# Moving the input maxima, the SiLU result and the gated product out of SBUF scratch and into the PSUM banks the matmuls have finished with

A Trainium2 kernel in raw Bass, reviewed for correctness before it was run.

## The reference

~~~python
import numpy as np
import jax
import jax.numpy as jnp
def _softmax(x, axis=-1):
    return jax.nn.softmax(x, axis=axis)
def _gelu(x):
    return jax.nn.gelu(x, approximate=True)
def _silu(x):
    return jax.nn.silu(x)
def _sigmoid(x):
    return jax.nn.sigmoid(x)
def _layernorm(x, axis=-1, eps=1e-05):
    m = jnp.mean(x, axis=axis, keepdims=True)
    v = jnp.var(x, axis=axis, keepdims=True)
    return (x - m) / jnp.sqrt(v + eps)
def _scatter_add(tgt, idx, src, axis=0):
    return tgt.at[idx].add(src)
def _segment_sum(src, seg, n):
    return jax.ops.segment_sum(src, seg, n)
kernel_name = 'mk_adaln_ffn_d1_seqx_r8_a66c99'
def setup_inputs(seed: int=0):
    np.random.seed(seed)
    _w = jnp.asarray
    def _rec_inputs():
        import jax
        import jax.numpy as jnp
        _rk = jax.random.key(seed)
        x = -7.109e-05 + 0.9999 * jax.random.normal(jax.random.fold_in(_rk, 1), (64, 32, 512), jnp.float32)
        _lenS = 32 - jax.random.randint(jax.random.fold_in(_rk, 7), (64,), 0, max(1, 32 // 4) + 1, jnp.int32)
        _lenS2 = 32 - jax.random.randint(jax.random.fold_in(_rk, 8), (64,), 0, max(1, 32 // 4) + 1, jnp.int32)
        itok_B_0_15 = jax.random.randint(jax.random.fold_in(_rk, 11), (64,), 0, 16, jnp.int32)
        return (x, itok_B_0_15)
    x, itok_B_0_15 = _rec_inputs()
    def _L0_cond_setup():
        import jax, jax.numpy as jnp
        import numpy as np
        B, C, T = (64, 32, 512)
        S, D = (16, 32)
        key = jax.random.key(seed)
        k1, k2, k3 = jax.random.split(key, 3)
        x = jax.random.normal(k1, (B, C, T), dtype=jnp.float32)
        condition = jax.random.randint(k2, (B,), 0, S, dtype=jnp.int64)
        bound = float(np.sqrt(6.0 / C))
        weights = jax.random.uniform(k3, (S, C, D), dtype=jnp.float32, minval=-bound, maxval=bound)
        return {'x': x, 'condition': condition, 'weights': weights}
    _L0_cond_all = _L0_cond_setup()
    _L0_cond_in = {k: v for k, v in _L0_cond_all.items() if k in ('weights',)}
    del _L0_cond_all
    def _L0_ffn_setup():
        import jax, jax.numpy as jnp
        import numpy as np
        H = 512
        I = 256
        SWIGLU_LIMIT = 10.0
        QMAX = 127.0
        def _quantize_weight(w):
            s = jnp.maximum(jnp.max(jnp.abs(w), axis=1) / QMAX, 1e-08)
            q = jnp.clip(jnp.round(w / s[:, None]), -QMAX, QMAX)
            return (q.astype(jnp.float32), s.astype(jnp.float32))
        def _dynamic_quant(x, inv_smooth):
            xs = x.astype(jnp.float32) * inv_smooth
            scale = jnp.maximum(jnp.max(jnp.abs(xs), axis=-1, keepdims=True) / QMAX, 1e-08)
            q = jnp.clip(jnp.round(xs / scale), -QMAX, QMAX)
            return (q, scale)
        def _quant_gemm(q, x_scale, w_q, w_scale):
            acc = q @ w_q.T
            return acc * x_scale * w_scale[None, :]
        key = jax.random.key(seed)
        ks = jax.random.split(key, 4)
        x = jax.random.normal(ks[0], (2, 512, H), dtype=jnp.float32)
        w_gate, s_wgate = _quantize_weight(jax.random.normal(ks[1], (I, H)) * 0.02)
        w_up, s_wup = _quantize_weight(jax.random.normal(ks[2], (I, H)) * 0.02)
        w_down, s_wdown = _quantize_weight(jax.random.normal(ks[3], (H, I)) * 0.02)
        inv_gate = jnp.ones((H,), jnp.float32)
        inv_up = jnp.ones((H,), jnp.float32)
        inv_inter = jnp.ones((I,), jnp.float32)
        return {'x': x, 'w_gate': w_gate, 's_wgate': s_wgate, 'w_up': w_up, 's_wup': s_wup, 'w_down': w_down, 's_wdown': s_wdown, 'inv_gate': inv_gate, 'inv_up': inv_up, 'inv_inter': inv_inter}
    _L0_ffn_all = _L0_ffn_setup()
    _L0_ffn_in = {k: v for k, v in _L0_ffn_all.items() if k in ('w_gate', 's_wgate', 'w_up', 's_wup', 'w_down', 's_wdown', 'inv_gate', 'inv_up', 'inv_inter')}
    del _L0_ffn_all
    return {'x': x, 'itok_B_0_15': itok_B_0_15, 'L0_cond_weights': _L0_cond_in['weights'], 'L0_ffn_w_gate': _L0_ffn_in['w_gate'], 'L0_ffn_s_wgate': _L0_ffn_in['s_wgate'], 'L0_ffn_w_up': _L0_ffn_in['w_up'], 'L0_ffn_s_wup': _L0_ffn_in['s_wup'], 'L0_ffn_w_down': _L0_ffn_in['w_down'], 'L0_ffn_s_wdown': _L0_ffn_in['s_wdown'], 'L0_ffn_inv_gate': _L0_ffn_in['inv_gate'], 'L0_ffn_inv_up': _L0_ffn_in['inv_up'], 'L0_ffn_inv_inter': _L0_ffn_in['inv_inter']}
def reference(x, itok_B_0_15, L0_cond_weights, L0_ffn_w_gate, L0_ffn_s_wgate, L0_ffn_w_up, L0_ffn_s_wup, L0_ffn_w_down, L0_ffn_s_wdown, L0_ffn_inv_gate, L0_ffn_inv_up, L0_ffn_inv_inter):
    import jax
    import jax.numpy as jnp
    def _L0_cond_ref(x, condition, weights):
        import jax, jax.numpy as jnp
        import numpy as np
        B, C, T = (64, 32, 512)
        S, D = (16, 32)
        W = weights[condition]
        return jnp.einsum('bct,bcd->bdt', x, W)
    def _L0_ffn_ref(x, w_gate, s_wgate, w_up, s_wup, w_down, s_wdown, inv_gate, inv_up, inv_inter):
        import jax, jax.numpy as jnp
        import numpy as np
        H = 512
        I = 256
        SWIGLU_LIMIT = 10.0
        QMAX = 127.0
        def _quantize_weight(w):
            s = jnp.maximum(jnp.max(jnp.abs(w), axis=1) / QMAX, 1e-08)
            q = jnp.clip(jnp.round(w / s[:, None]), -QMAX, QMAX)
            return (q.astype(jnp.float32), s.astype(jnp.float32))
        def _dynamic_quant(x, inv_smooth):
            xs = x.astype(jnp.float32) * inv_smooth
            scale = jnp.maximum(jnp.max(jnp.abs(xs), axis=-1, keepdims=True) / QMAX, 1e-08)
            q = jnp.clip(jnp.round(xs / scale), -QMAX, QMAX)
            return (q, scale)
        def _quant_gemm(q, x_scale, w_q, w_scale):
            acc = q @ w_q.T
            return acc * x_scale * w_scale[None, :]
        orig_shape = x.shape
        x_flat = x.reshape(-1, H).astype(jnp.bfloat16)
        qg, sg = _dynamic_quant(x_flat, inv_gate)
        qu, su = _dynamic_quant(x_flat, inv_up)
        gate_out = _quant_gemm(qg, sg, w_gate, s_wgate)
        up_out = _quant_gemm(qu, su, w_up, s_wup)
        inter = jax.nn.silu(gate_out) * up_out
        inter = jnp.clip(inter, -SWIGLU_LIMIT, SWIGLU_LIMIT).astype(jnp.bfloat16)
        qi, si = _dynamic_quant(inter, inv_inter)
        out = _quant_gemm(qi, si, w_down, s_wdown)
        return out.reshape(orig_shape)
    x = x + _L0_ffn_ref(_L0_cond_ref(x, itok_B_0_15, L0_cond_weights), L0_ffn_w_gate, L0_ffn_s_wgate, L0_ffn_w_up, L0_ffn_s_wup, L0_ffn_w_down, L0_ffn_s_wdown, L0_ffn_inv_gate, L0_ffn_inv_up, L0_ffn_inv_inter)
    return x
_drawn_inputs = setup_inputs
def setup_inputs(seed=0):
    import zlib
    import numpy as np
    out = dict(_drawn_inputs(seed))
    spreads = {'L0_ffn_inv_gate': (1.0, 0.6), 'L0_ffn_inv_up': (1.0, 0.6), 'L0_ffn_inv_inter': (1.0, 0.6)}
    factors = {'L0_ffn_s_wgate': 4.754, 'L0_ffn_s_wup': 5.421, 'L0_ffn_s_wdown': 5.045}
    for name, (base, spread) in spreads.items():
        noise = np.random.default_rng([zlib.crc32(name.encode()), seed]).standard_normal(out[name].shape)
        drawn = base * np.exp(spread * noise) if base else spread * noise
        out[name] = jnp.asarray(drawn.astype(out[name].dtype))
    for name, factor in factors.items():
        out[name] = (out[name] * factor).astype(out[name].dtype)
    return out
~~~

## The kernel before

This version passed the check below.

~~~python
import numpy as np
import concourse.bass as bass
from concourse import mybir
from contextlib import ExitStack
F32, BF16, F16, I32 = mybir.dt.float32, mybir.dt.bfloat16, mybir.dt.float16, mybir.dt.int32
ALU, ACT, AX = mybir.AluOpType, mybir.ActivationFunctionType, mybir.AxisListType
P = 128
QMAX, LEAST_SCALE, LIMIT = 127.0, 1e-8, 10.0
OFFSET = 1536
OFFSET_BITS = int(np.float16(OFFSET).view(np.uint16))
ROUND_TO_F16 = float(3 * 2 ** 22 + OFFSET_BITS)
def adaln_ffn(nc, x, token, mix_w, w_gate, s_gate, w_up, s_up, w_down, s_down, inv_gate, inv_up, inv_inter, out):
    B, C, T = x.shape
    S = mix_w.shape[0]
    I = w_gate.shape[0]
    PER = P // C
    TILES = B * C // P
    PARTS = 3
    MIX_HEAD, MIX_EARLY = 8, 3
    WARM_UP = 52
    SHARED = 1
    GPSIMD_MID = (0, 1, 2)
    X_HEAD = 4
    TC, IC = T // P, I // P
    x_rows = x.rearrange("b c t -> (b c) t")
    out_rows = out.rearrange("b c t -> (b c) t")
    picked_dram = nc.dram_tensor("picked_dram", [B, C * C], F32, kind="Internal").ap()
    ctx = ExitStack()
    with ctx:
        def sb(name, shape, dt):
            return ctx.enter_context(nc.sbuf_tensor(name, shape, dt))
        def pb(name, shape, dt):
            return ctx.enter_context(nc.psum_tensor(name, shape, dt))
        def sem(name):
            return ctx.enter_context(nc.semaphore(name))
        ident_f16 = sb("ident_f16", [P, P], F16)
        ident_bf16 = sb("ident_bf16", [P, P], BF16)
        tokens = sb("tokens", [B, 1], I32)
        token_row = sb("token_row", [1, B], I32)
        picked = sb("picked", [B, C * C], F32)
        mix_all = sb("mix_all", [P, TILES, P], F32)
        inv_in = sb("inv_in", [P, 2, T], F32)
        inv_mid = sb("inv_mid", [P, I], F32)
        s_in = sb("s_in", [P, 2, I], F32)
        s_out = sb("s_out", [P, T], F32)
        raw = [sb(f"raw{j}", [P, 3, 1024], F32) for j in range(PARTS)]
        w_t = [sb(f"w_t{j}", [P, 3, 1024], BF16) for j in range(PARTS)]
        ones = sb("ones", [P, 1], F32)
        rest = sb("rest", [P, 1024], F32)
        rest_sums = sb("rest_sums", [P, 2], F32)
        flag = sb("flag", [1, 1], F32)
        x_sb = sb("x_sb", [P, TILES * T], F32)
        mix = [sb(f"mix{p}", [P, P], F32) for p in range(2)] * 2
        y_bf = [sb(f"y_bf{p}", [P, T], BF16) for p in range(2)] * 2
        xs = [sb(f"xs{p}", [P, 2, T], F32) for p in range(2)] * 2
        amax = [sb(f"amax{p}", [P, 2], F32) for p in range(2)] * 2
        scale = [sb(f"scale{r}", [P, 2], F32) for r in range(4)]
        rscale = [sb(f"rscale{p}", [P, 2], F32) for p in range(2)] * 2
        q = [sb(f"q{p}", [P, 2, T], F32) for p in range(2)] * 2
        q_t = [sb(f"q_t{p}", [P, 2, TC, P], BF16) for p in range(2)] * 2
        gu = [sb(f"gu{p}", [P, 2, I], F32) for p in range(2)] * 2
        silu = [sb(f"silu{p}", [P, I], F32) for p in range(2)] * 2
        inter = [sb(f"inter{p}", [P, I], BF16) for p in range(2)] * 2
        clipped = [sb(f"clipped{p}", [P, I], BF16) for p in range(2)] * 2
        xm = [sb(f"xm{p}", [P, I], F32) for p in range(2)] * 2
        amax_m = [sb(f"amax_m{p}", [P, 1], F32) for p in range(2)] * 2
        scale_m = [sb(f"scale_m{p}", [P, 1], F32) for p in range(2)] * 2
        rscale_m = [sb(f"rscale_m{p}", [P, 1], F32) for p in range(2)] * 2
        qm = [sb(f"qm{p}", [P, I], F32) for p in range(2)] * 2
        qm_t = [sb(f"qm_t{p}", [P, IC, P], BF16) for p in range(2)] * 2
        ffn = [sb(f"ffn{p}", [P, T], F32) for p in range(2)] * 2
        res = [sb(f"res{p}", [P, T], F32) for p in range(2)] * 2
        y_ps = [pb(f"y_ps{p}", [P, T], F32) for p in range(2)] * 2
        qt_ps = [pb(f"qt_ps{p}", [P, 2, TC, P], F16) for p in range(2)] * 2
        gu_ps = [pb(f"gu_ps{p}", [P, 2, I], F32) for p in range(2)] * 2
        qmt_ps = pb("qmt_ps", [P, 2, 2 * IC, P], F16)
        o_ps = pb("o_ps", [P, T], F32)
        wt_ps = [gu_ps[0][:, :, :].rearrange("p a b -> p (a b)").bitcast(BF16),
                 gu_ps[1][:, :, :].rearrange("p a b -> p (a b)").bitcast(BF16),
                 o_ps[:, :].bitcast(BF16)]
        def f16_low(t):
            return t.bitcast(F16)[:, ::2]
        def bf16_top(t):
            return t.bitcast(BF16)[:, 1::2]
        def low_bits(t):
            return t.bitcast(mybir.dt.uint16)[:, ::2]
        token_in, consts_in, scales_in = sem("token_in"), sem("consts_in"), sem("scales_in")
        w_in = [sem(f"w_in{m}") for m in range(3)]
        ident_zero, ident_done, mix_zero = sem("ident_zero"), sem("ident_done"), sem("mix_zero")
        ones_done, rest_done, rest_total, flag_done = sem("ones_done"), sem("rest_done"), sem("rest_total"), sem("flag_done")
        left_done, wt_done, wt_out = sem("left_done"), sem("wt_done"), sem("wt_out")
        x_head = [sem(f"x_head{t}") for t in range(X_HEAD)]
        x_in = [sem(f"x_in{p}") for p in range(2)] * 2
        picked_in = sem("picked_in")
        row_in, picked_out, blocks_in = sem("row_in"), sem("picked_out"), sem("blocks_in")
        early_in = [sem(f"early_in{t}") for t in range(MIX_EARLY)]
        mix_in = [sem(f"mix_in{p}") for p in range(2)] * 2
        stored = [sem(f"stored{p}") for p in range(2)] * 2
        y_done, ybf_done, xs_done = sem("y_done"), sem("ybf_done"), sem("xs_done")
        xs_gate_done = sem("xs_gate_done")
        amax_done, scale_done, rscale_done = sem("amax_done"), sem("scale_done"), sem("rscale_done")
        qg_done, qu_done, qt_done, qt_out = sem("qg_done"), sem("qu_done"), sem("qt_done"), sem("qt_out")
        gu_done, gu_out, silu_done = sem("gu_done"), sem("gu_out"), sem("silu_done")
        inter_done, clip_done = sem("inter_done"), sem("clip_done")
        xm_done = [sem(f"xm_done{p}") for p in range(2)] * 2
        amaxm_done, scalem_done, rscalem_done = sem("amaxm_done"), sem("scalem_done"), sem("rscalem_done")
        qm_done, qmt_done, qmt_out = sem("qm_done"), sem("qmt_done"), sem("qmt_out")
        down_done, ffn_done, res_done = sem("down_done"), sem("ffn_done"), sem("res_done")
        last_res_done = sem("last_res_done")
        def exists(t):
            return not isinstance(t, int) or 0 <= t < TILES
        def reused(t):
            return not isinstance(t, int) or t >= 2
        def fills(t, p):
            return t - p % 2 + 2
        def run(stages, i, c, begun):
            for stage, lag in stages:
                if exists(i - lag) and not (isinstance(i, int) and i - lag < begun.get(stage, 0)):
                    stage(i - lag, (c - lag) % 4)
        def steps(engine, stages, begun, body=4):
            lags = [lag for _, lag in stages]
            first = max(lags) + 2
            last = TILES + min(lags)
            last -= last % 2
            first += (last - first) % body
            for i in range(min(lags), first):
                run(stages, i, i % 4, begun)
            with engine.Fori(0, (last - first) // body) as turn:
                for k in range(body):
                    run(stages, turn * body + (first + k), (first + k) % 4, begun)
            for i in range(last, TILES + max(lags)):
                run(stages, i, i % 4, begun)
        def load_head(queue, t):
            queue.dma_start(x_sb[:, t * T:(t + 1) * T], x_rows[t * P:(t + 1) * P, :]).then_inc(x_head[t], 16)
        def load_weights(queue, m, w):
            queue.dma_start(raw[0][:, m, :].rearrange("p (b k) -> p b k", k=w.shape[1]),
                            w.rearrange("(b p) k -> p b k", p=P)).then_inc(w_in[m], 16)
        def early_blocks(queue, tiles, batches):
            for t in tiles:
                for j in batches:
                    s = queue.value_load(token_row[0:1, t * PER + j:t * PER + j + 1], min_val=0, max_val=S - 1)
                    queue.dma_start(mix_all[j * C:(j + 1) * C, t, j * C:(j + 1) * C],
                                    mix_w[bass.ds(s, 1), :, :].rearrange("o c d -> (o c) d")
                                    ).then_inc(early_in[t], 16)
        block = ctx.enter_context(nc.Block())
        @block.sync
        def _(sp):
            def load(t, p):
                if not isinstance(t, int) or t >= X_HEAD + 2:
                    sp.wait_ge(y_done, t - 1)
                sp.dma_start(x_sb[:, bass.ds(t * T, T)], x_rows[bass.ds(t * P, P), :]).then_inc(x_in[p], 16)
            def load_mix(t, p):
                if isinstance(t, int) and t == MIX_HEAD:
                    sp.wait_ge(blocks_in, 16 * PER)
                if not isinstance(t, int) or t >= MIX_HEAD + 2:
                    sp.wait_ge(y_done, t - 1)
                sp.dma_start(mix[p][:, :], mix_all[:, bass.ds(t, 1), :].rearrange("p o r -> p (o r)")
                             ).then_inc(mix_in[p], 16)
            def store(t, p):
                if isinstance(t, int) and t == TILES - 1:
                    sp.wait_ge(last_res_done, 1)
                else:
                    sp.wait_ge(res_done, t + 1)
                sp.dma_start(out_rows[bass.ds(t * P, P), :], res[p][:, :]).then_inc(stored[p], 16)
            sp.dma_start(token_row[:, :], token.unsqueeze(0)).then_inc(row_in, 16)
            sp.dma_start(tokens[:, :], token.unsqueeze(1)).then_inc(token_in, 16)
            for t in range(2):
                load_head(sp, t)
            sp.wait_ge(row_in, 16)
            sp.wait_ge(mix_zero, 1)
            early_blocks(sp, range(0, 2), range(0, PER // 2))
            sp.wait_ge(picked_in, 16)
            sp.dma_start(picked_dram, picked[:, :]).then_inc(picked_out, 16)
            load_head(sp, 2)
            early_blocks(sp, range(2, MIX_EARLY), range(0, PER // 2))
            load_head(sp, 3)
            sp.wait_ge(picked_out, 16)
            sp.wait_ge(mix_zero, 2)
            for j in range(PER):
                sp.dma_start(mix_all[j * C:(j + 1) * C, MIX_EARLY:TILES, j * C:(j + 1) * C],
                             picked_dram.rearrange("(k j) (c d) -> j c k d", j=PER, c=C)[j, :, MIX_EARLY:TILES, :]
                             ).then_inc(blocks_in, 16)
            load_weights(sp, 2, w_down)
            for vector, dst in ((s_gate, s_in[:, 0, :]), (s_up, s_in[:, 1, :])):
                sp.dma_start(dst, vector.partition_broadcast(P)).then_inc(scales_in, 16)
            for vector, dst in ((inv_inter, inv_mid[:, :]), (s_down, s_out[:, :])):
                sp.dma_start(dst, vector.partition_broadcast(P)).then_inc(scales_in, 16)
            steps(sp, ((load, -2), (load_mix, -2), (store, 6)), {load: X_HEAD, load_mix: MIX_HEAD}, body=2)
            for p in range(2):
                sp.wait_ge(stored[p], 16 * (TILES // 2))
        @block.gpsimd
        def _(pool):
            def diagonal(n, ident):
                pool.wait_ge(ident_zero, n + 1)
                pool.affine_select(out=ident[:, :], in_=ident[:, :], compare_op=ALU.not_equal, fill=1.0,
                                   base=0, pattern=[[-1, P]], channel_multiplier=1).then_inc(ident_done, 1)
            diagonal(0, ident_bf16)
            pool.wait_ge(token_in, 16)
            pool.indirect_dma_start(picked[:, :], None, mix_w.rearrange("s c d -> s (c d)"),
                                    bass.IndirectOffsetOnAxis(ap=tokens[:, 0:1].bitcast(mybir.dt.uint32), axis=0)
                                    ).then_inc(picked_in, 16)
            load_weights(pool, 0, w_gate)
            pool.wait_ge(picked_in, 16)
            diagonal(1, ident_f16)
            load_weights(pool, 1, w_up)
            pool.wait_ge(consts_in, 32)
            def smooth(t, p):
                pool.wait_ge(ybf_done, t + 1)
                if reused(t):
                    pool.wait_ge(qg_done, t - 1)
                    pool.wait_ge(qu_done, t - 1)
                if isinstance(t, int) and t < SHARED:
                    nc.gpsimd.tensor_tensor(xs[p][:, 1, :], y_bf[p][:, :], inv_in[:, 1, :], ALU.mult).then_inc(xs_done, 1)
                else:
                    nc.gpsimd.tensor_tensor(xs[p][:, :, :], y_bf[p][:, :].unsqueeze(1).to_broadcast([P, 2, T]),
                                            inv_in[:, :, :], ALU.mult).then_inc(xs_done, 1)
            def residual(t, p):
                if isinstance(t, int) and t == TILES - 1:
                    return
                pool.wait_ge(ffn_done, t + 1)
                if reused(t):
                    pool.wait_ge(stored[p], 8 * fills(t - 2, p))
                nc.gpsimd.tensor_tensor(res[p][:, :], ffn[p][:, :], x_sb[:, bass.ds(t * T, T)],
                                        ALU.add).then_inc(res_done, 1)
            def smooth_mid(t, p):
                if p in GPSIMD_MID:
                    if isinstance(t, int) and t < 2:
                        pool.wait_ge(scales_in, 64)
                    pool.wait_ge(clip_done, t + 1)
                    if reused(t):
                        pool.wait_ge(qm_done, t - 1)
                    nc.gpsimd.tensor_tensor(xm[p][:, :], clipped[p][:, :], inv_mid[:, :],
                                            ALU.mult).then_inc(xm_done[p], 2)
            steps(pool, ((smooth, 0), (residual, 6), (smooth_mid, 3)), {})
        @block.scalar
        def _(act):
            act.preload_act_table(ACT.Silu)
            for vector, dst in ((inv_gate, inv_in[:, 0, :]), (inv_up, inv_in[:, 1, :])):
                act.dma_start(dst, vector.partition_broadcast(P)).then_inc(consts_in, 16)
            act.wait_ge(row_in, 16)
            act.wait_ge(mix_zero, 1)
            early_blocks(act, range(0, 2), range(PER // 2, PER))
            def y_out(t, p):
                act.wait_ge(y_done, t + 1)
                if reused(t):
                    act.wait_ge(xs_done, t - 1)
                    if isinstance(t, int) and t - 2 < SHARED:
                        act.wait_ge(xs_gate_done, t - 1)
                nc.scalar.activation(y_bf[p][:, :], y_ps[p][:, :], ACT.Copy).then_inc(ybf_done, 1)
            def weight_out(n):
                act.wait_ge(wt_done, n + 1)
                nc.scalar.activation(w_t[n // 3][:, n % 3, :], wt_ps[n % 3], ACT.Copy).then_inc(wt_out, 1)
            def quantise(m, done):
                def stage(t, p):
                    act.wait_ge(rscale_done, t + 1)
                    if reused(t):
                        act.wait_ge(qt_done, t - 1)
                    nc.scalar.activation(q[p][:, m, :], xs[p][:, m, :], ACT.Copy, bias=ROUND_TO_F16,
                                         scale=rscale[p][:, m:m + 1]).then_inc(done, 1)
                return stage
            def quantise_mid(t, p):
                act.wait_ge(rscalem_done, t + 1)
                if reused(t):
                    act.wait_ge(qmt_done, t - 1)
                nc.scalar.activation(qm[p][:, :], xm[p][:, :], ACT.Copy, bias=ROUND_TO_F16,
                                     scale=rscale_m[p][:, 0:1]).then_inc(qm_done, 1)
            def q_out(t, p):
                act.wait_ge(qt_done, t + 1)
                if reused(t):
                    act.wait_ge(gu_done, t - 1)
                nc.scalar.activation(q_t[p][:, :, :, :], qt_ps[p][:, :, :, :], ACT.Copy,
                                     bias=-float(OFFSET)).then_inc(qt_out, 1)
            def gate_silu(t, p):
                act.wait_ge(gu_out, t + 1)
                nc.scalar.activation(silu[p][:, :], gu[p][:, 0, :], ACT.Silu,
                                     scale=scale[p][:, 0:1]).then_inc(silu_done, 1)
            def qm_out(t, p):
                act.wait_ge(qmt_done, t + 1)
                if reused(t):
                    act.wait_ge(down_done, t - 1)
                nc.scalar.activation(qm_t[p][:, :, :], qmt_ps[:, p % 2, 0:IC, :], ACT.Copy,
                                     bias=-float(OFFSET)).then_inc(qmt_out, 1)
            quantise_gate, quantise_up = quantise(0, qg_done), quantise(1, qu_done)
            order = ((y_out, 0), (quantise_mid, 5), (q_out, 2), (gate_silu, 3), (quantise_up, 1),
                     (quantise_gate, 1), (qm_out, 5))
            y_out(0, 0)
            early_blocks(act, range(2, MIX_EARLY), range(PER // 2, PER))
            y_out(1, 1)
            weight_out(0)
            quantise_up(0, 0)
            weight_out(1)
            quantise_gate(0, 0)
            q_out(0, 0)
            y_out(2, 2)
            quantise_gate(1, 1)
            quantise_up(1, 1)
            weight_out(2)
            act.wait_ge(flag_done, 1)
            with act.If(act.value_load(flag[0:1, 0:1].bitcast(I32)) != 0):
                for n in range(3, 3 * PARTS):
                    weight_out(n)
            steps(act, order, {y_out: 3, quantise_up: 2, quantise_gate: 2, q_out: 1})
        @block.vector
        def _(dve):
            dve.memset(mix_all[:, 0:MIX_EARLY, :], 0.0).then_inc(mix_zero, 1)
            for ident in (ident_bf16, ident_f16):
                dve.memset(ident[:, :], 0.0).then_inc(ident_zero, 1)
            dve.memset(mix_all[:, MIX_EARLY:TILES, :], 0.0).then_inc(mix_zero, 1)
            dve.memset(ones[:, :], 1.0).then_inc(ones_done, 1)
            def smooth_gate(t, p):
                dve.wait_ge(ybf_done, t + 1)
                if t == 0:
                    dve.wait_ge(consts_in, 32)
                if reused(t):
                    dve.wait_ge(qg_done, t - 1)
                nc.vector.tensor_tensor(xs[p][:, 0, :], y_bf[p][:, :], inv_in[:, 0, :], ALU.mult).then_inc(xs_gate_done, 1)
            def amax_in(t, p):
                dve.wait_ge(xs_done, t + 1)
                if isinstance(t, int) and t < SHARED:
                    dve.wait_ge(xs_gate_done, t + 1)
                nc.vector.tensor_reduce(amax[p][:, :], xs[p][:, :, :], AX.X, ALU.max,
                                        apply_absolute_value=True).then_inc(amax_done, 1)
            def scale_in(t, p):
                dve.wait_ge(amax_done, t + 1)
                nc.vector.tensor_scalar(scale[p][:, :], amax[p][:, :], 1.0 / QMAX, LEAST_SCALE,
                                        ALU.mult, ALU.max).then_inc(scale_done, 1)
            def rscale_in(t, p):
                dve.wait_ge(scale_done, t + 1)
                nc.vector.reciprocal(rscale[p][:, :], scale[p][:, :]).then_inc(rscale_done, 1)
            def gate_up_out(t, p):
                dve.wait_ge(gu_done, t + 1)
                nc.vector.tensor_tensor(gu[p][:, :, :], gu_ps[p][:, :, :], s_in[:, :, :],
                                        ALU.mult).then_inc(gu_out, 1)
            def intermediate(t, p):
                dve.wait_ge(silu_done, t + 1)
                nc.vector.scalar_tensor_tensor(inter[p][:, :], gu[p][:, 1, :], scale[p][:, 1:2],
                                               silu[p][:, :], ALU.mult, ALU.mult).then_inc(inter_done, 1)
            def clip(t, p):
                dve.wait_ge(inter_done, t + 1)
                if reused(t) and (p + 2) % 4 in GPSIMD_MID:
                    dve.wait_ge(xm_done[p], fills(t - 2, p))
                nc.vector.tensor_scalar(clipped[p][:, :], inter[p][:, :], LIMIT, -LIMIT,
                                        ALU.min, ALU.max).then_inc(clip_done, 1)
            def smooth_mid(t, p):
                if p not in GPSIMD_MID:
                    dve.wait_ge(clip_done, t + 1)
                    if reused(t):
                        dve.wait_ge(qm_done, t - 1)
                    nc.vector.tensor_tensor(xm[p][:, :], clipped[p][:, :], inv_mid[:, :],
                                            ALU.mult).then_inc(xm_done[p], 2)
            def amax_mid(t, p):
                dve.wait_ge(xm_done[p], fills(t, p))
                nc.vector.tensor_reduce(amax_m[p][:, :], xm[p][:, :], AX.X, ALU.max,
                                        apply_absolute_value=True).then_inc(amaxm_done, 1)
            def scale_mid(t, p):
                dve.wait_ge(amaxm_done, t + 1)
                if reused(t):
                    dve.wait_ge(ffn_done, t - 1)
                nc.vector.tensor_scalar(scale_m[p][:, :], amax_m[p][:, :], 1.0 / QMAX, LEAST_SCALE,
                                        ALU.mult, ALU.max).then_inc(scalem_done, 1)
            def rscale_mid(t, p):
                dve.wait_ge(scalem_done, t + 1)
                nc.vector.reciprocal(rscale_m[p][:, :], scale_m[p][:, :]).then_inc(rscalem_done, 1)
            def down_out(t, p):
                dve.wait_ge(down_done, t + 1)
                if reused(t):
                    dve.wait_ge(res_done, t - 1)
                nc.vector.scalar_tensor_tensor(ffn[p][:, :], o_ps[:, :], scale_m[p][:, 0:1], s_out[:, :],
                                               ALU.mult, ALU.mult).then_inc(ffn_done, 1)
            def rest_in_gate_up():
                dve.wait_ge(w_in[0], 16)
                dve.wait_ge(w_in[1], 16)
                nc.vector.scalar_tensor_tensor(rest[:, :], low_bits(raw[0][:, 0, :]), 1.0, low_bits(raw[0][:, 1, :]),
                                               ALU.mult, ALU.add, accum_out=rest_sums[:, 0:1]).then_inc(rest_done, 1)
            def rest_in_down():
                dve.wait_ge(w_in[2], 16)
                nc.vector.tensor_reduce(rest_sums[:, 1:2], low_bits(raw[0][:, 2, :]), AX.X, ALU.max).then_inc(rest_done, 1)
            def raise_flag():
                dve.wait_ge(rest_total, 1)
                nc.vector.tensor_reduce(flag[:, :], qmt_ps[0:1, 0, 0, 0:4].bitcast(F32), AX.X,
                                        ALU.add).then_inc(flag_done, 1)
            order = ((intermediate, 3), (scale_mid, 4), (clip, 3), (rscale_mid, 4), (amax_in, 0), (gate_up_out, 2),
                     (scale_in, 0), (smooth_mid, 3), (rscale_in, 0), (down_out, 5), (amax_mid, 3))
            smooth_gate(0, 0)
            amax_in(0, 0)
            scale_in(0, 0)
            rscale_in(0, 0)
            rest_in_gate_up()
            amax_in(1, 1)
            scale_in(1, 1)
            rscale_in(1, 1)
            rest_in_down()
            raise_flag()
            dve.wait_ge(flag_done, 1)
            with dve.If(dve.value_load(flag[0:1, 0:1].bitcast(I32)) != 0):
                for j in range(1, PARTS):
                    for m in range(3):
                        if j > 1:
                            dve.wait_ge(left_done, m + 1)
                        nc.vector.tensor_tensor(raw[j][:, m, :], raw[j - 1][:, m, :], bf16_top(raw[j - 1][:, m, :]),
                                                ALU.subtract).then_inc(left_done, 1)
            dve.wait_ge(scales_in, 64)
            steps(dve, order, {amax_in: 2, scale_in: 2, rscale_in: 2})
            last, p = TILES - 1, (TILES - 1) % 2
            dve.wait_ge(ffn_done, TILES)
            dve.wait_ge(stored[p], 16 * (TILES // 2 - 1))
            nc.vector.tensor_tensor(res[p][:, :], ffn[p][:, :], x_sb[:, last * T:(last + 1) * T],
                                    ALU.add).then_inc(last_res_done, 1)
        @block.tensor
        def _(pe):
            def keep_warm(products):
                pe.wait_ge(ident_done, 1)
                for _ in range(products):
                    nc.tensor.matmul(qmt_ps[:, 0, IC:2 * IC, :].rearrange("p c r -> p (c r)").bitcast(F32),
                                     ident_bf16[:, :], ident_bf16[:, :], start=True, stop=True)
            def transpose_weight(n):
                j, m = n // 3, n % 3
                if n == 0:
                    pe.wait_ge(ident_done, 2)
                if j == 0:
                    pe.wait_ge(w_in[m], 16)
                blocks, chunks = (IC, TC) if m < 2 else (TC, IC)
                for b in range(blocks):
                    for c in range(chunks):
                        src = raw[j][:, m, (b * chunks + c) * P:(b * chunks + c + 1) * P]
                        dst = wt_ps[m][:, (c * blocks + b) * P:(c * blocks + b + 1) * P]
                        last = nc.tensor.transpose(dst, bf16_top(src), ident_bf16[:, :])
                last.then_inc(wt_done, 1)
            def add_rests():
                pe.wait_ge(ones_done, 1)
                pe.wait_ge(rest_done, 2)
                nc.tensor.matmul(qmt_ps[0:1, 0, 0, 0:4].bitcast(F32), ones[:, :], rest_sums[:, :],
                                 start=True, stop=True).then_inc(rest_total, 1)
            def mix_in_batch(t, p):
                if isinstance(t, int) and t < X_HEAD:
                    pe.wait_ge(x_head[t], 16)
                else:
                    pe.wait_ge(x_in[p], 8 * fills(t, p) - 8 * X_HEAD)
                if isinstance(t, int) and t < MIX_HEAD:
                    pe.wait_ge(early_in[t] if t < MIX_EARLY else blocks_in, 16 * PER)
                    matrix = mix_all[:, t, :]
                else:
                    pe.wait_ge(mix_in[p], 8 * fills(t, p) - 8 * MIX_HEAD)
                    matrix = mix[p][:, :]
                if reused(t):
                    pe.wait_ge(ybf_done, t - 1)
                nc.tensor.matmul(y_ps[p][:, :], matrix, x_sb[:, bass.ds(t * T, T)],
                                 start=True, stop=True).then_inc(y_done, 1)
            def transpose_q(t, p):
                pe.wait_ge(qg_done, t + 1)
                pe.wait_ge(qu_done, t + 1)
                if reused(t):
                    pe.wait_ge(qt_out, t - 1)
                for m in range(2):
                    for c in range(TC):
                        last = nc.tensor.transpose(qt_ps[p][:, m, c, :],
                                                   f16_low(q[p][:, m, c * P:(c + 1) * P]), ident_f16[:, :])
                last.then_inc(qt_done, 1)
            def gate_up(parts):
                def stage(t, p):
                    pe.wait_ge(qt_out, t + 1)
                    if reused(t):
                        pe.wait_ge(gu_out, t - 1)
                    for m in range(2):
                        for j in range(parts):
                            for c in range(TC):
                                last = nc.tensor.matmul(gu_ps[p][:, m, :], q_t[p][:, m, c, :],
                                                        w_t[j][:, m, c * I:(c + 1) * I],
                                                        start=(j == 0 and c == 0),
                                                        stop=(j == parts - 1 and c == TC - 1))
                    last.then_inc(gu_done, 1)
                return stage
            def transpose_mid(t, p):
                pe.wait_ge(qm_done, t + 1)
                if reused(t):
                    pe.wait_ge(qmt_out, t - 1)
                for c in range(IC):
                    last = nc.tensor.transpose(qmt_ps[:, p % 2, c, :], f16_low(qm[p][:, c * P:(c + 1) * P]),
                                               ident_f16[:, :])
                last.then_inc(qmt_done, 1)
            def down(parts):
                def stage(t, p):
                    pe.wait_ge(qmt_out, t + 1)
                    if not isinstance(t, int) or t >= 1:
                        pe.wait_ge(ffn_done, t)
                    for j in range(parts):
                        for c in range(IC):
                            last = nc.tensor.matmul(o_ps[:, :], qm_t[p][:, c, :], w_t[j][:, 2, c * T:(c + 1) * T],
                                                    start=(j == 0 and c == 0),
                                                    stop=(j == parts - 1 and c == IC - 1))
                    last.then_inc(down_done, 1)
                return stage
            def all_steps(parts):
                gate_up_products, down_products = gate_up(parts), down(parts)
                order = ((mix_in_batch, 0), (transpose_mid, 6), (gate_up_products, 3), (transpose_q, 2),
                         (down_products, 6))
                steps(pe, order, {mix_in_batch: 4, transpose_q: 2})
            keep_warm(WARM_UP)
            mix_in_batch(0, 0)
            mix_in_batch(1, 1)
            transpose_weight(0)
            transpose_weight(1)
            mix_in_batch(2, 2)
            transpose_q(0, 0)
            mix_in_batch(3, 3)
            transpose_weight(2)
            add_rests()
            transpose_q(1, 1)
            pe.wait_ge(flag_done, 1)
            pe.wait_ge(wt_out, 3)
            with pe.If(pe.value_load(flag[0:1, 0:1].bitcast(I32)) != 0):
                for n in range(3, 3 * PARTS):
                    pe.wait_ge(left_done, n - 2)
                    pe.wait_ge(wt_out, n - 2)
                    transpose_weight(n)
                pe.wait_ge(wt_out, 3 * PARTS)
                all_steps(PARTS)
            with pe.Else():
                all_steps(1)
_INS = ["x", "itok_B_0_15", "L0_cond_weights", "L0_ffn_w_gate", "L0_ffn_s_wgate", "L0_ffn_w_up", "L0_ffn_s_wup",
        "L0_ffn_w_down", "L0_ffn_s_wdown", "L0_ffn_inv_gate", "L0_ffn_inv_up", "L0_ffn_inv_inter"]
def kernel(**inputs):
    import concourse.bacc as bacc
    from concourse.bass_utils import run_bass_kernel_spmd
    nc = bacc.Bacc("TRN2", target_bir_lowering=False, num_devices=1)
    arrays, args = {}, []
    for name in _INS:
        a = np.ascontiguousarray(inputs[name])
        arrays[f"in_{name}"] = a
        args.append(nc.dram_tensor(f"in_{name}", a.shape, mybir.dt.from_np(a.dtype), kind="ExternalInput").ap())
    args.append(nc.dram_tensor("out", inputs["x"].shape, mybir.dt.float32, kind="ExternalOutput").ap())
    adaln_ffn(nc, *args)
    r = run_bass_kernel_spmd(nc, [arrays], core_ids=[0])
    return r.results[0]["out"]
~~~

## The change

The change drops three sets of SBUF scratch tiles (`amax`, `silu`, `inter`). It keeps those intermediates in the PSUM banks `y_ps` and `gu_ps`, whose matmul results have already been evacuated. The product stays in fp32 until the clip, which writes the bf16 result. The tensor engine's reuse waits move to the new last readers: `scale_done` for `y_ps` and `clip_done` for `gu_ps`.

~~~diff
--- before.py
+++ after.py
@@ -52,16 +52,13 @@
         x_sb = sb("x_sb", [P, TILES * T], F32)
         mix = [sb(f"mix{p}", [P, P], F32) for p in range(2)] * 2
         y_bf = [sb(f"y_bf{p}", [P, T], BF16) for p in range(2)] * 2
         xs = [sb(f"xs{p}", [P, 2, T], F32) for p in range(2)] * 2
-        amax = [sb(f"amax{p}", [P, 2], F32) for p in range(2)] * 2
         scale = [sb(f"scale{r}", [P, 2], F32) for r in range(4)]
         rscale = [sb(f"rscale{p}", [P, 2], F32) for p in range(2)] * 2
         q = [sb(f"q{p}", [P, 2, T], F32) for p in range(2)] * 2
         q_t = [sb(f"q_t{p}", [P, 2, TC, P], BF16) for p in range(2)] * 2
         gu = [sb(f"gu{p}", [P, 2, I], F32) for p in range(2)] * 2
-        silu = [sb(f"silu{p}", [P, I], F32) for p in range(2)] * 2
-        inter = [sb(f"inter{p}", [P, I], BF16) for p in range(2)] * 2
         clipped = [sb(f"clipped{p}", [P, I], BF16) for p in range(2)] * 2
         xm = [sb(f"xm{p}", [P, I], F32) for p in range(2)] * 2
         amax_m = [sb(f"amax_m{p}", [P, 1], F32) for p in range(2)] * 2
         scale_m = [sb(f"scale_m{p}", [P, 1], F32) for p in range(2)] * 2
@@ -271,9 +268,9 @@
                 nc.scalar.activation(q_t[p][:, :, :, :], qt_ps[p][:, :, :, :], ACT.Copy,
                                      bias=-float(OFFSET)).then_inc(qt_out, 1)
             def gate_silu(t, p):
                 act.wait_ge(gu_out, t + 1)
-                nc.scalar.activation(silu[p][:, :], gu[p][:, 0, :], ACT.Silu,
+                nc.scalar.activation(gu_ps[p][:, 0, :], gu[p][:, 0, :], ACT.Silu,
                                      scale=scale[p][:, 0:1]).then_inc(silu_done, 1)
             def qm_out(t, p):
                 act.wait_ge(qmt_done, t + 1)
                 if reused(t):
@@ -317,13 +314,13 @@
             def amax_in(t, p):
                 dve.wait_ge(xs_done, t + 1)
                 if isinstance(t, int) and t < SHARED:
                     dve.wait_ge(xs_gate_done, t + 1)
-                nc.vector.tensor_reduce(amax[p][:, :], xs[p][:, :, :], AX.X, ALU.max,
+                nc.vector.tensor_reduce(y_ps[p][:, 0:2], xs[p][:, :, :], AX.X, ALU.max,
                                         apply_absolute_value=True).then_inc(amax_done, 1)
             def scale_in(t, p):
                 dve.wait_ge(amax_done, t + 1)
-                nc.vector.tensor_scalar(scale[p][:, :], amax[p][:, :], 1.0 / QMAX, LEAST_SCALE,
+                nc.vector.tensor_scalar(scale[p][:, :], y_ps[p][:, 0:2], 1.0 / QMAX, LEAST_SCALE,
                                         ALU.mult, ALU.max).then_inc(scale_done, 1)
             def rscale_in(t, p):
                 dve.wait_ge(scale_done, t + 1)
                 nc.vector.reciprocal(rscale[p][:, :], scale[p][:, :]).then_inc(rscale_done, 1)
@@ -332,15 +329,15 @@
                 nc.vector.tensor_tensor(gu[p][:, :, :], gu_ps[p][:, :, :], s_in[:, :, :],
                                         ALU.mult).then_inc(gu_out, 1)
             def intermediate(t, p):
                 dve.wait_ge(silu_done, t + 1)
-                nc.vector.scalar_tensor_tensor(inter[p][:, :], gu[p][:, 1, :], scale[p][:, 1:2],
-                                               silu[p][:, :], ALU.mult, ALU.mult).then_inc(inter_done, 1)
+                nc.vector.scalar_tensor_tensor(gu_ps[p][:, 1, :], gu[p][:, 1, :], scale[p][:, 1:2],
+                                               gu_ps[p][:, 0, :], ALU.mult, ALU.mult).then_inc(inter_done, 1)
             def clip(t, p):
                 dve.wait_ge(inter_done, t + 1)
                 if reused(t) and (p + 2) % 4 in GPSIMD_MID:
                     dve.wait_ge(xm_done[p], fills(t - 2, p))
-                nc.vector.tensor_scalar(clipped[p][:, :], inter[p][:, :], LIMIT, -LIMIT,
+                nc.vector.tensor_scalar(clipped[p][:, :], gu_ps[p][:, 1, :], LIMIT, -LIMIT,
                                         ALU.min, ALU.max).then_inc(clip_done, 1)
             def smooth_mid(t, p):
                 if p not in GPSIMD_MID:
                     dve.wait_ge(clip_done, t + 1)
@@ -442,9 +439,9 @@
                 else:
                     pe.wait_ge(mix_in[p], 8 * fills(t, p) - 8 * MIX_HEAD)
                     matrix = mix[p][:, :]
                 if reused(t):
-                    pe.wait_ge(ybf_done, t - 1)
+                    pe.wait_ge(scale_done, t - 1)
                 nc.tensor.matmul(y_ps[p][:, :], matrix, x_sb[:, bass.ds(t * T, T)],
                                  start=True, stop=True).then_inc(y_done, 1)
             def transpose_q(t, p):
                 pe.wait_ge(qg_done, t + 1)
@@ -459,9 +456,9 @@
             def gate_up(parts):
                 def stage(t, p):
                     pe.wait_ge(qt_out, t + 1)
                     if reused(t):
-                        pe.wait_ge(gu_out, t - 1)
+                        pe.wait_ge(clip_done, t - 1)
                     for m in range(2):
                         for j in range(parts):
                             for c in range(TC):
                                 last = nc.tensor.matmul(gu_ps[p][:, m, :], q_t[p][:, m, c, :],
~~~

## The check

The check is the build for the chip, then a run in the instruction-level simulator with its race detector on. The run must end, and the outputs must be finite and agree with the reference within bounds. The ways it can end:

A. it passes
B. a data race: two accesses to the same memory (SBUF, PSUM or DRAM) that nothing orders, a PSUM bank conflict among them
C. a semaphore race: a wait that different increments can meet, or an increment or clear that is not ordered with a wait and can change what the wait sees
D. deadlock or hang: instructions wait on each other for ever, whether the build finds the cycle, the simulator stops, or the run times out
E. NaN or inf turns up in an output or on the way
F. wrong values: finite, but they differ from the reference by more than the check allows
G. a read of memory that was never written or still holds another tile's data, or an access out of bounds
H. the build refuses the kernel: no space, an operand or instruction that the hardware rules do not allow, or a check of the builder such as low-precision accumulation
I. the chip stops the program with an error

## The review, before the run

**`y_ps[p]`.** The accesses for tile t run in this order:
- PE `mix_in_batch(t)` writes the bank.
- ACT `y_out` reads it and raises `ybf_done`.
- Pool `smooth` waits `ybf_done, t + 1` and raises `xs_done`.
- DVE `amax_in` waits `xs_done, t + 1` and writes columns 0:2.
- `scale_in` waits `amax_done, t + 1` and reads them.

The maxima therefore land only after ACT has left the bank. This order is transitive through Pool. The old version already relied on that path to protect `rscale[p]`. Tile 0 also has a direct `ybf_done` wait in `smooth_gate`.

Reuse is guarded by `pe.wait_ge(scale_done, t - 1)`, so `scale_in(0..t-2)` are complete. That implies `y_out(t-2)` is complete, so replacing `ybf_done` loses nothing. The other parity is a different bank, since 512 fp32 is exactly 2 KiB.

**`gu_ps[p]`.** The accesses for tile t run in this order:
- PE `gate_up` writes both halves.
- DVE `gate_up_out` reads both and raises `gu_out`.
- ACT `gate_silu` waits `gu_out, t + 1` and writes half 0.
- DVE `intermediate` waits `silu_done, t + 1`, reads half 0 and writes half 1.
- `clip` waits `inter_done, t + 1` and reads half 1.
- PE overwrites at t+2 after `clip_done, t - 1`, evaluated for the new tile.

Between `gate_up_out(t)` and `intermediate(t)`, DVE runs only `scale_in`, `smooth_mid`, `rscale_in`, `down_out`, `amax_mid`, `scale_mid` and, for the next tile, nothing on this bank. ACT and DVE therefore never meet in it. The weight transposes that alias `gu_ps` finish before `pe.wait_ge(wt_out, 3)` (or `3 * PARTS`), before the first `gate_up`.

**Deadlock, the least trusted place.** Both PE waits now look further down the pipeline.

- Steady state, `mix_in_batch(i)`: it needs `scale_in(i-2)` from DVE step i-2. In that step `gate_up_out(i-4)` comes first and needs `gate_up(i-4)` from PE step i-1, already issued. `intermediate(i-5)` needs ACT step i-2, whose `q_out(i-4)` needs PE step i-2.
- Steady state, `gate_up(i-3)` in PE step i: it needs `clip(i-5)` in DVE step i-2. That needs `gate_silu(i-5)` in ACT step i-2, which again depends on PE step i-2 at latest.
- Entry: `mix_in_batch(2)` needs `scale_done` 1, and `mix_in_batch(3)` needs 2. DVE gives these before `rest_in_down` and `raise_flag`. They depend on `w_in[0]`, `w_in[1]`, `y_out(0)` and `y_out(1)`, none of which needs PE work after tile 1's mix and the first weight transposes.
- Step 4: `mix_in_batch(4)` needs `scale_in(2)`, after `gate_up_out(0)`. `gate_up(0)` is PE step 3, ahead of step 4.

No cycle closes. SP's `load` and `store` still hang on `y_done` and `res_done` as before.

**Semaphores.** `scale_done` and `clip_done` each rise once per tile, from DVE alone, reaching 16. Extra waiters do no harm and nothing clears them.

**SBUF reuse.** `gu[p]` is rewritten by `gate_up_out(t+2)` only after DVE has waited for `silu_done` and `inter_done` of t. `scale` still rotates over four tiles.

**Hardware rules.** `intermediate` has one PSUM tensor input (`gu_ps[p][:, 0, :]`); `gu` and the scalar are in SBUF. The Trainium skill's PSUM page limits a VectorE instruction to one PSUM tensor input and PSUM writes to 4-byte types. All three new outputs are fp32. Input and output halves do not overlap. GpSimd still reads only SBUF.

**Accumulation bits.** Engine writes leave the bits alone. Each next group starts with `start=True`, so leftover maxima or products are overwritten. The m=1 start clears bits over the m=0 half after that group has finished, as before.

**Numerics.** The old code rounded to bf16 and then clipped; the new code clips and then rounds. The limit 10 is exact in bf16 and rounding is monotonic, so the values match, and this order is the reference's own. The maxima remain fp32.

**Leftover names.** No use of `amax`, `silu` or `inter` as buffers remains.

Chances: A 93%, B 2.5%, C 0.5%, D 1.5%, E 0.3%, F 0.7%, G 0.5%, H 0.8%, I 0.2%.

Forecast: A

## The result

The version passed the check. It also gave the right result on a Trainium2 chip.

## Which parts matter

Each of these was run through the same check:

- the change without its part at lines 56 to 56 (from `amax = [sb(f"amax{p}", [P, 2], F32) for p in range(2)] * 2`) of the kernel before: passed the check
- the change without its part at lines 446 to 463 (from `pe.wait_ge(ybf_done, t - 1)`) of the kernel before: failed with a data race ("PsumBankConflict: PSUM bank conflict (core 0): PE WRITE(y_ps0) and the earlier DVE READ(y_ps0) both use PSUM bank 0, partitions 0-31, and nothing orders them: the earlier instruction is DVE instruction #8 and engine PE is only synchronized with DVE instructions through #3. Two engines may not access one 2048-byte PSUM bank within the same 32-partition quadrant at the same time, reads included and whether or not their bytes overlap (here partitions 0-127 on DVE and 0-127 on PE): the bank is one single-ported RAM per partition and the hardware does not arb")

## Why

**The result.** The version passed, and a Trainium2 run also gave the right result. `y_ps` and `gu_ps` now stay in use by the vector engine after the matmul result has been read out. The tensor engine's reuse waits were moved to the new last reader of each bank; for `y_ps`, the run without the moved waits shows that the pass depends on this.

**`y_ps[p]`, writing the maxima after the copy-out.** `y_out` raises `ybf_done`, and GpSimd's `smooth` waits `pool.wait_ge(ybf_done, t + 1)` and raises `xs_done`. `amax_in` waits `dve.wait_ge(xs_done, t + 1)`, so ScalarE has left the bank before `y_ps[p][:, 0:2]` is written. `scale_in` then waits `amax_done, t + 1`.

**`y_ps[p]`, reuse two tiles later.** `pe.wait_ge(scale_done, t - 1)` means that `scale_in` has finished for tiles 0 to t-2, and t-2 is the tile that last used this bank.

The run with lines 446 to 463 left out decides this. It failed with "PE WRITE(y_ps0) and the earlier DVE READ(y_ps0)". Counting vector instructions from one gives five memsets, `smooth_gate(0)`, `amax_in(0)`, then `scale_in(0)` as #8, whose read fits the report. "Only synchronized with DVE instructions through #3" fits the second identity memset, which reaches the tensor engine through `ident_zero` and `ident_done`. The write that fits is `mix_in_batch(2)`: `ybf_done` at 1 shows only that ScalarE has copied tile 0 out.

**`gu_ps[p]`.** The chain is `gate_up`, `gate_up_out`, `gate_silu` into half 0, `intermediate` reading half 0 into half 1, and `clip` reading half 1. Each link has its own wait: `gu_done`, `gu_out`, `silu_done`, `inter_done`. Then `pe.wait_ge(clip_done, t - 1)` frees the bank. The old `gu_out` wait by itself covers only `gate_up_out`, not the three later accesses.

The range left out covers both waits, and the report names only `y_ps0`. Whether the `clip_done` wait is needed on its own was not run. By reading, other chains carry much of the same fact. `q_out(t)` follows `quantise_mid(t-3)` on ScalarE, which waits for `rscale_mid(t-3)`, and the vector engine issues that after `clip(t-2)`. No such predecessor exists at t = 2. There, `mix_in_batch(5)` comes before `gate_up(2)` in the tensor engine's step 5 and waits for `scale_in(3)`, which the vector engine issues after `clip(0)`.

**No deadlock.**
- In the tensor engine's code, `gate_up(0)` (step 3) comes before `mix_in_batch(4)` (step 4).
- In the vector engine's step 2, `gate_up_out(0)` comes before `scale_in(2)`.
- `mix_in_batch(4)` waits for `scale_in(2)`, whose engine waits for `gate_up(0)`, already issued.

By reading, one step more lag for `gate_up` would place `gate_up(0)` behind `mix_in_batch(4)` in step 4 and close a cycle; not run.

**Operand rules and numbers.** `intermediate` takes one PSUM tensor input, `gu_ps[p][:, 0, :]`; its other inputs are in SBUF. The Trainium skill's PSUM page allows VectorE one PSUM tensor input and asks for 4-byte writes; all three new outputs are F32. Each matmul group begins with a `start`, so the leftover maxima and products are overwritten. The clip now comes before the bf16 rounding, as in the reference.

**What does not matter.** Keeping the `amax` tiles passed, so deleting them is only clean-up. The other parts were not run separately.

## On a chip

A simulator pass does not by itself show how close in time two engines come to one PSUM bank on the chip, where the skill's PSUM page says that a collision raises an error status and can give wrong reads or dropped writes. Here a Trainium2 run is reported as giving the right result. It is one reported result, and no timing or repeat runs are shown.

## The review in hindsight

The forecast was right. The step that decided it was naming the new last reader of each bank and matching it to the moved wait: "Reuse is guarded by `pe.wait_ge(scale_done, t - 1)`, so `scale_in(0..t-2)` are complete." The run without the moved waits failed on exactly that bank. The deadlock counts, step by step with lags, also agree with the code.

One detail is wrong but harmless. The review says that between `gate_up_out(t)` and `intermediate(t)` the vector engine runs a list that includes `scale_mid`. In `order`, `intermediate` comes first in a step and `scale_mid` second, so `scale_mid` falls after it. None of the listed stages touches the bank, so the conclusion stands.

The review used both moved waits as guards and did not ask whether each was needed. It did not look at whether `clip(t-2)` already reaches the tensor engine through `rscale_mid`, `quantise_mid` and `q_out`. That would not have changed the forecast.

## What to carry to other kernels

When an intermediate moves into a PSUM bank that a matmul has finished with, find each engine's new last access to the bank and check that the next matmul is ordered after it, not only after the old copy-out. The run with the old waits shows that a wait on the ScalarE copy-out does not by itself order the next matmul after a later read by the vector engine; here this was reported as a bank conflict. Then check that the later wait closes no cycle by placing each producer and consumer at its step, and that no vector instruction takes two PSUM tensor inputs.
